# A change to a kernel

A Trainium2 kernel in raw Bass. Each change is traced through the code before it is run; then its result is given, and at the end why.

## The inputs

The reference program's inputs, by name, type and shape:

~~~text
x: float32 [3125, 64]
src: int32 [103125]
dst: int32 [103125]
edge_attr_64: float32 [103125, 64]
L0_gnn_enc_node_w: float32 [64, 64]
L0_gnn_enc_node_b: float32 [64]
L0_gnn_enc_edge_w: float32 [64, 64]
L0_gnn_enc_edge_b: float32 [64]
L0_gnn_ln_g: float32 [4, 64]
L0_gnn_ln_b: float32 [4, 64]
L0_gnn_mlp1_w: float32 [4, 64, 128]
L0_gnn_mlp1_b: float32 [4, 128]
L0_gnn_mlp_ln_g: float32 [4, 128]
L0_gnn_mlp_ln_b: float32 [4, 128]
L0_gnn_mlp2_w: float32 [4, 128, 64]
L0_gnn_mlp2_b: float32 [4, 64]
L0_gnn_t: float32 [4]
~~~

## The kernel

This version passes the check below. Parts that the changes do not touch are left out, as marked.

~~~python
import concourse.bass as bass
from concourse import mybir
from contextlib import ExitStack
P = 128
F = 64
HID = 128
LAYERS = 4
NODES = 3125
EDGES = 103125
NT = -(-NODES // P)
NP_ROWS = NT * P
HALVES = 2
CH = 1024
KT = CH // P
BANK = 512
SLOTS = 3
XS = 4
SQ = 32
NSQ = CH // SQ
FB = F // SQ
NSTORE = P // SQ
EA = -(-EDGES // HALVES)
EB = EDGES - EA
COLS = -(-EA // BANK) * BANK
NBLK = -(-COLS // CH)
TAIL = [512, 512, 256, 128, 128]
WIDTHS = [CH] * ((COLS - sum(TAIL)) // CH) + TAIL
STARTS = [sum(WIDTHS[:_c]) for _c in range(len(WIDTHS))]
NCH = len(WIDTHS)
ROWS = P // HALVES
RC = COLS // ROWS
SKIP = (COLS - EA) // P
BOUNDARY_ROW = NBLK * CH * HALVES
ZERO_ROW = BOUNDARY_ROW + 1
TABLE_ROWS = BOUNDARY_ROW + 2
EPS_MSG = 1e-7
LN_EPS = 1e-5
BIG = 1.5e38
FAR = 1 << 20
GROUPS = [(0, 3), (3, 4), (7, 4), (11, 4), (15, 4), (19, 4), (23, 2)]
NG = len(GROUPS)
TG = 4
H0_GROUPS = [(0, 7), (7, 7), (14, 7), (21, 4)]
KEY_SLOTS = 3
KEEP_CHUNKS = 2
KEEP_SLOTS = 2
NKEEP = -(-NCH // KEEP_CHUNKS)
GB = 5
PIECES_1H = NT // GB
SPLIT = 2
PARTS = [(0, SPLIT), (SPLIT, PIECES_1H)]
HOT_SLOTS = 2
BIT_SLOTS = 3
FIRST_CHOSEN = [c for c in range(NCH) if c % 2 == 0 and 4 <= c <= 48]
CHOSEN = [c for c in range(NCH) if c < 2 or (c % 2 == 0 or c % 8 == 5) and 4 <= c <= 48]
BUILD_SLOT = {0: 50, 1: 52}
BANKS = sorted(set(FIRST_CHOSEN + CHOSEN), key=lambda c: BUILD_SLOT.get(c, c))
BANK_SLOTS = [BUILD_SLOT.get(c, c) for c in BANKS]
NB1H = len(BANKS)
PART_SCALE = [2.0 ** 14, 2.0 ** 13, 2.0 ** 11, 2.0 ** 7, 2.0 ** -1]
BANK_COLS = HALVES * BANK
SUB = NB1H * BANK_COLS // P
assert ROWS * RC == COLS and sum(n for _, n in GROUPS) == NT and sum(n for _, n in H0_GROUPS) == NT
def width(c):
    return WIDTHS[c]
def tiles(c):
    return width(c) // P
def first_tile(c):
    return SKIP if c == 0 else 0
def chosen(layer):
    return FIRST_CHOSEN if layer == 0 else CHOSEN
def bank_of(c):
    return BANKS.index(c)
def bank_built_for(slot):
    return BANK_SLOTS.index(slot) if slot in BANK_SLOTS else None
def pieces_before(layer, c):
    past = len(FIRST_CHOSEN) + (layer - 1) * len(CHOSEN) if layer > 0 else 0
    return PIECES_1H * (past + sum(k < c for k in chosen(layer)))
def hot_slot(c):
    return CHOSEN.index(c) % HOT_SLOTS
def loads_before(layer, c):
    per_layer = sum(hot_slot(k) == hot_slot(c) for k in CHOSEN)
    return (layer - 1) * per_layer + CHOSEN.index(c) // HOT_SLOTS
def gathered_tiles(layer, c):
    return BANK // P if c in chosen(layer) else tiles(c)
def block_of(c):
    return STARTS[c] // CH, STARTS[c] % CH
def keep_chunks(b):
    return range(b * KEEP_CHUNKS, min((b + 1) * KEEP_CHUNKS, NCH))
GATHERS_UP_TO = []
for _g in range(LAYERS * NCH):
    _c = _g % NCH
    GATHERS_UP_TO.append((GATHERS_UP_TO[_g - SLOTS] if _g >= SLOTS else 0) + HALVES * (gathered_tiles(_g // NCH, _c) - first_tile(_c)))
assert sum(WIDTHS) == COLS and NCH % SLOTS == 0 and NCH % 2 == 0 and NT % GB == 0 and SUB * P == NB1H * BANK_COLS
assert all(tiles(c) == KT for c in BANKS) and min(BANK_SLOTS) >= 4 and SKIP < BANK // P
def gnn_kernel(nc, x_nodes, x_t, dst_stream, src_tiles, src_banks, attr_t, enc_node_w, enc_node_b, enc_edge_w, enc_edge_b,
               ln_g, ln_b, mlp1, mlp_ln_g, mlp_ln_b, mlp2_w, mlp2_b, t_in,
# ... lines 98 to 100 left out
    ALU, ACT, AX = mybir.AluOpType, mybir.ActivationFunctionType, mybir.AxisListType
# ... lines 102 to 104 left out
    z_rows = z_table.rearrange("(t p) f -> p t f", p=P)
    rows_by_chunk = rows_table[0:BOUNDARY_ROW, :].rearrange("(c b i h) (f e) -> c (h f) i b e", c=NBLK, i=SQ, h=HALVES, f=FB)
    with ExitStack() as ctx:
        def sb(name, shape, dt=f32):
            return ctx.enter_context(nc.sbuf_tensor(name, shape, dt))
        def slots(name, n, shape, dt=f32):
            return [sb(f"{name}{s}", shape, dt) for s in range(n)]
        def sem(name):
            return ctx.enter_context(nc.semaphore(name))
        def sems(name, n):
            return [sem(f"{name}{s}") for s in range(n)]
        ident = sb("ident", [P, P])
        ones = sb("ones", [P, P])
        eps_col = sb("eps_col", [P, 1])
        enc_edge2 = sb("enc_edge2", [P, P])
        edge_bias = sb("edge_bias", [P, 1])
        enc_node = sb("enc_node", [F + 1, F])
        w1 = sb("w1", [F + 1, LAYERS, HID])
        w2 = sb("w2", [HID, LAYERS, F])
        b2 = sb("b2", [P, LAYERS, F])
        w1_mean = sb("w1_mean", [F + 1, LAYERS])
        w2_mean = sb("w2_mean", [HID, LAYERS])
        b2_mean = sb("b2_mean", [P, LAYERS])
        g1c = sb("g1c", [HID, LAYERS])
        b1c = sb("b1c", [HID, LAYERS])
        lng = sb("lng", [P, LAYERS, F])
        lnb = sb("lnb", [P, LAYERS, F])
        tcol = sb("tcol", [P, LAYERS])
        keep8 = slots("keep", KEEP_SLOTS, [P, KEEP_CHUNKS * CH], u8)
        one_hot = sb("one_hot", [P, PIECES_1H, GB, BANK_COLS], fp8)
        z_parts = sb("z_parts", [P, NT, 3, F], bf16)
        scale_of = sb("scale_of", [P, NT])
        bit_value = sb("bit_value", [P, GB])
        lane_off = sb("lane_off", [P, 1])
        idx = sb("idx", [P, NBLK * KT * HALVES], i32)
        attr = slots("attr", SLOTS, [P, CH])
        gath = slots("gath", SLOTS, [P, KT * HALVES * F])
        msg = slots("msg", SLOTS, [P, CH])
        decay = slots("decay", SLOTS, [P, CH])
        top = slots("top", 2, [P, 1])
        state_all = sb("state_all", [P, 2, 2, CH])
        state = [state_all[:, s] for s in range(2)]
        rows_all = sb("rows_all", [P, 2, NSQ, 2, SQ])
        rows = [rows_all[:, s] for s in range(2)]
        below = state_all[:, :, :, :].rearrange("p a b c -> p (a b c)")[:, 0:NT * P].rearrange("p (t r) -> p t r", r=P)
# ... lines 150 to 160 left out
        BW = BANK_COLS // 4
        HOT_WORDS = PIECES_1H * GB * BANK_COLS // 4
        N_SHARED, N_AGG, N_BITS = 4 * TG * HID + 4 * TG * F, NT * 2 * F, (PIECES_1H + 1) * BW
# ... lines 164 to 166 left out
        hot = [one_hot, between[:, 0:HOT_WORDS].bitcast(fp8).rearrange("p (i k c) -> p i k c", i=PIECES_1H, k=GB)]
        def carve(at, n, inner):
            return shared[:, at:at + TG * inner * n].rearrange("p (s t e) -> p s t e", s=n, e=inner)
        hid_all, nb_all = carve(0, 2, HID), carve(4 * TG * HID, 2, F)
        hid, nb = [hid_all[:, s] for s in range(2)], [nb_all[:, s] for s in range(2)]
        hidT = [shared[:, (2 + s) * TG * HID:(3 + s) * TG * HID] for s in range(2)]
        z_rest = shared[:, 0:NT * F].rearrange("p (t f) -> p t f", f=F)
        bits_now = [shared[:, 0:N_BITS], between[:, N_SHARED + N_AGG:N_SHARED + N_AGG + N_BITS], sb("bits_third", [P, N_BITS])[:, :]]
        bits_words = [b.bitcast(i32) for b in bits_now]
        lane_bytes = [b[:, PIECES_1H * BW:(PIECES_1H + 1) * BW].bitcast(u8) for b in bits_now]
        lane_bits = [shared[:, (PIECES_1H + 1) * BW:(PIECES_1H + 1 + GB) * BW].bitcast(i32),
                     x_sb[:, :, :].rearrange("p t f -> p (t f)")[:, 0:GB * BW].bitcast(i32)]
        lane_miss = shared[:, (PIECES_1H + 1 + GB) * BW:(PIECES_1H + 2 + GB) * BW].bitcast(u8)
        node_in = slots("node_in", 2, [P, TG, F])
        inT = slots("inT", 2, [F + 1, TG * P])
        sq1 = [gath[1][:, s * TG * HID:(s + 1) * TG * HID].rearrange("p (t e) -> p t e", e=HID) for s in range(2)]
        sq2 = slots("sq2", 2, [P, TG, F])
        sq3 = [attr[2][:, s * TG * F:(s + 1) * TG * F].rearrange("p (t f) -> p t f", f=F) for s in range(2)]
        zn = slots("zn", 2, [P, TG, F])
        yn = [attr[s][:, 0:TG * F].rearrange("p (t f) -> p t f", f=F) for s in range(2)]
        var1, sd1, rstd1 = (slots(n, 2, [P, TG]) for n in ("var1", "sd1", "rstd1"))
        var2, sd2, rstd2 = (slots(n, 2, [P, TG]) for n in ("var2", "sd2", "rstd2"))
        var3, sd3, rstd3, mean3 = (slots(n, 2, [P, TG]) for n in ("var3", "sd3", "rstd3", "mean3"))
        agg_parts = agg.rearrange("p t (f q j) -> p t f q j", q=2, j=SQ)
        agg_flat = between[:, N_SHARED:N_SHARED + N_AGG]
        keys = agg_flat[:, 0:RC]
        key_rows = [agg_flat[:, (1 + i) % KEY_SLOTS * RC:((1 + i) % KEY_SLOTS + 1) * RC] for i in range(KEY_SLOTS)]
# ... lines 194 to 198 left out
        blk, five, power = (scratch[:, n * SUB:(n + 1) * SUB] for n in (3, 4, 5))
# ... lines 200 to 222 left out
        X = [ctx.enter_context(nc.psum_tensor(f"X{s}", [P, CH], f32)) for s in range(XS)]
# ... lines 224 to 227 left out
        def ends_at(layer):
            return X[(layer + 1) * NCH % XS][0:1, :]
        h0_bank = [in_bank[0], in_bank[1], hid_bank[0], hid_bank[1]]
        settled = sem("settled")
        x_landed, dst_landed, consts_landed, consts_set = sem("x_landed"), sem("dst_landed"), sem("consts_landed"), sem("consts_set")
        params_landed, t_landed, idx_landed, nodes_landed = sem("params_landed"), sem("t_landed"), sem("idx_landed"), sem("nodes_landed")
        pool_set, ident_set, zero_stored = sem("pool_set"), sem("ident_set"), sem("zero_stored")
        keep_ready, keep_stored, keep_landed = sem("keep_ready"), sem("keep_stored"), sems("keep_landed", KEEP_SLOTS)
        banks_landed, bits_steps, bits_ready, bits_stored = sem("banks_landed"), sem("bits_steps"), sem("bits_ready"), sem("bits_stored")
        bits_landed, off_lane, spread, built = sems("bits_landed", BIT_SLOTS), sem("off_lane"), sem("spread"), sem("built")
        used, hot_stored, hot_landed = sem("used"), sems("hot_stored", len(PARTS)), [sems(f"hot_landed{s}_", len(PARTS)) for s in range(HOT_SLOTS)]
        split_steps, z_split, attr_used = sem("split_steps"), sem("z_split"), sem("attr_used")
        keys_stored, prep = sem("keys_stored"), sem("prep")
        diag_ready, bounds_ready, h0_ready, h0_copied = sem("diag_ready"), sem("bounds_ready"), sem("h0_ready"), sem("h0_copied")
        rows_found, keys_gathered = sem("rows_found"), sems("keys_gathered", KEY_SLOTS)
        keys_counted, counted_under, pos_ready = sem("keys_counted"), sem("counted_under"), sem("pos_ready")
        centred, weights_ready = sem("centred"), sem("weights_ready")
        z_shifted, z_ready, z_stored = sem("z_shifted"), sem("z_ready"), sem("z_stored")
        attr_landed, gathered, stored = sems("attr_landed", SLOTS), sems("gathered", SLOTS), sems("stored", 2)
        x_ready, msg_ready, tm_ready, pen_ready = sem("x_ready"), sem("msg_ready"), sem("tm_ready"), sem("pen_ready")
        first_max, run_max, last_max, shifted = sem("first_max"), sem("run_max"), sem("last_max"), sem("shifted")
        above_ready, exp_ready, below_ready, decay_ready = sem("above_ready"), sem("exp_ready"), sem("below_ready"), sem("decay_ready")
        weighted, den_ready, num_ready = sem("weighted"), sem("den_ready"), sem("num_ready")
        den_turned, rows_ready = sem("den_turned"), sem("rows_ready")
        ends_t, ends_shifted, ends_exped, ends_step = sem("ends_t"), sem("ends_shifted"), sem("ends_exped"), sem("ends_step")
        ends_ready, ends_stored = sem("ends_ready"), sem("ends_stored")
        agg_gathered = sems("agg_gathered", NG)
        nb_ready = sem("nb_ready")
        node_step, in_ready, in_t, in_copied = sem("node_step"), sem("in_ready"), sem("in_t"), sem("in_copied")
# ... lines 257 to 262 left out
        N_X, N_DST, N_CONST, N_PARAM = 3, 6, 3, 7
        PREP_CHUNKS = range(1, 1 + NT)
        @block.sync
        def _(sp):
            sp.dma_start(enc_node[0:F, :], enc_node_w).then_inc(x_landed, 16)
            sp.dma_start(enc_node[F:F + 1, :], enc_node_b).then_inc(x_landed, 16)
            sp.dma_start(xT[0:F, :], x_t).then_inc(x_landed, 16)
            for h in range(HALVES):
                sp.dma_start(dnow[h * ROWS:(h + 1) * ROWS, :], dst_now[h]).then_inc(dst_landed, 16)
                sp.dma_start(dbef[h * ROWS:(h + 1) * ROWS, :], dst_before[h]).then_inc(dst_landed, 16)
                sp.dma_start(last_i[:, h:h + 1], dst_stream[h:h + 1, COLS:COLS + 1].broadcast_to([P, 1])).then_inc(dst_landed, 16)
            sp.dma_start(idx[:, :], src_tiles).then_inc(idx_landed, 16)
            sp.wait_ge(consts_set, 1)
            for h in range(HALVES):
                sp.dma_start(enc_edge2[h * F:(h + 1) * F, h * F:(h + 1) * F], enc_edge_w).then_inc(consts_landed, 16)
            sp.dma_start(edge_bias[:, :], enc_edge_b).then_inc(consts_landed, 16)
            def load_attr(g):
                if g >= SLOTS:
                    sp.wait_ge(attr_used, g - SLOTS + 1)
                c = g % NCH
                blk, at = block_of(c)
                sp.dma_start(attr[g % SLOTS][:, 0:width(c)], attr_t[blk * P:(blk + 1) * P, at:at + width(c)])\
                    .then_inc(attr_landed[g % SLOTS], 16)
            def load_keep(k):
                layer, b = k // NKEEP, k % NKEEP
                if k >= KEEP_SLOTS:
                    layer_was, b_was = (k - KEEP_SLOTS) // NKEEP, (k - KEEP_SLOTS) % NKEEP
                    sp.wait_ge(pen_ready, layer_was * NCH + keep_chunks(b_was)[-1] + 1)
                at = STARTS[keep_chunks(b)[0]]
                n = sum(width(c) for c in keep_chunks(b))
                for h in range(HALVES):
                    sp.dma_start(keep8[k % KEEP_SLOTS][h * F:(h + 1) * F, 0:n],
                                 keep_stream[h][:, at:at + n].broadcast_to([F, n])).then_inc(keep_landed[k % KEEP_SLOTS], 16)
            def store_rows(layer, c, parts):
                g = layer * NCH + c
                blk, at = block_of(c)
                b0 = at // SQ
                n = NSQ - b0 if layer == 0 and c == NCH - 1 else width(c) // SQ
                sp.wait_ge(rows_ready, g + 1)
                for a in parts:
                    sp.dma_start(rows_by_chunk[blk, a, :, b0:b0 + n, :],
                                 rows[g % 2][a * SQ:(a + 1) * SQ, 0:n].rearrange("i b q j -> i b (q j)")).then_inc(stored[g % 2], 16)
            def load_bits(n):
                if n == 0:
                    sp.wait_ge(bits_stored, 16)
                    sp.wait_ge(z_split, 1)
                if n >= BIT_SLOTS:
                    sp.wait_ge(built, (n - BIT_SLOTS + 1) * PIECES_1H)
                sp.dma_start(bits_now[n % BIT_SLOTS].bitcast(u8).rearrange("p (r c) -> p r c", c=BANK_COLS),
                             bits_dram[:, n * BANK_COLS:(n + 1) * BANK_COLS].unsqueeze(0)
                             .broadcast_to([P, PIECES_1H + 1, BANK_COLS])).then_inc(bits_landed[n % BIT_SLOTS], 16)
            def store_part(n, part):
                a, b = PARTS[part]
                sp.wait_ge(built, n * PIECES_1H + b)
                sp.dma_start(one_hot_dram[n * P:(n + 1) * P, a:b], one_hot[:, a:b]).then_inc(hot_stored[part], 16)
            load_attr(0)
            sp.wait_ge(consts_set, 4)
            sp.wait_ge(keep_ready, 1)
            for h in range(HALVES):
                sp.dma_start(keep_stream[h][:, 0:COLS].rearrange("o (r c) -> (o r) c", c=RC),
                             keepc[h * ROWS:(h + 1) * ROWS, :]).then_inc(keep_stored, 16)
            for i, (t, n) in enumerate(H0_GROUPS):
                sp.wait_ge(h0_copied, i + 1)
                sp.dma_start(z_rows[:, t:t + n, :], z_sb[:, t:t + n, :]).then_inc(z_stored, 16)
            sp.wait_ge(keep_stored, 16 * HALVES)
            load_keep(0)
            sp.dma_start(tcol[:, :], t_in.broadcast_to([P, LAYERS])).then_inc(t_landed, 16)
            sp.wait_ge(keep_ready, 2)
            sp.dma_start(keys_dram, keys).then_inc(keys_stored, 16)
            load_attr(1)
            load_attr(2)
            for k in range(1, KEEP_SLOTS):
                load_keep(k)
            sp.wait_ge(rows_found, 1)
            sp.dma_start(src_i, src_banks).then_inc(banks_landed, 16)
            sp.wait_ge(bits_ready, 1)
            sp.dma_start(bits_dram.rearrange("r (q c) -> q r c", c=SUB), bits).then_inc(bits_stored, 16)
            load_bits(0)
            for n in range(1, BIT_SLOTS):
                load_bits(n)
            sp.dma_start(w1[:, :, :], mlp1).then_inc(params_landed, 16)
            sp.dma_start(w2[:, :, :], mlp2_w).then_inc(params_landed, 16)
            sp.dma_start(b2[:, :, :], mlp2_b.broadcast_to([P, LAYERS, F])).then_inc(params_landed, 16)
            sp.dma_start(g1c[:, :], mlp_ln_g).then_inc(params_landed, 16)
            sp.dma_start(b1c[:, :], mlp_ln_b).then_inc(params_landed, 16)
            sp.dma_start(lng[:, :, :], ln_g.broadcast_to([P, LAYERS, F])).then_inc(params_landed, 16)
            sp.dma_start(lnb[:, :, :], ln_b.broadcast_to([P, LAYERS, F])).then_inc(params_landed, 16)
            sp.dma_start(rows_table[ZERO_ROW:ZERO_ROW + 1, :], zero_row[:, :]).then_inc(zero_stored, 16)
            loaded = 3
            for layer in range(LAYERS):
                for c in range(NCH):
                    g = layer * NCH + c
                    if c % KEEP_CHUNKS == 0 and c < NCH - KEEP_CHUNKS and layer * NKEEP + c // KEEP_CHUNKS >= 1:
                        load_keep(layer * NKEEP + c // KEEP_CHUNKS + KEEP_SLOTS - 1)
                    while loaded <= min(g + SLOTS + 2, (layer + 1) * NCH + SLOTS - 1, LAYERS * NCH - 1):
                        load_attr(loaded)
                        loaded += 1
                    if layer == 0:
                        for part in (1, 0):
                            n = bank_built_for(c + 2 + (part == 0))
                            if n is not None:
                                store_part(n, part)
                        n = bank_built_for(c + 2)
                        if n is not None and n + BIT_SLOTS < NB1H:
                            load_bits(n + BIT_SLOTS)
                    if layer == LAYERS - 1 and c == 0:
                        sp.wait_ge(built, NB1H * PIECES_1H)
                        sp.dma_start(x_sb[:, :, :], x_nodes).then_inc(nodes_landed, 16)
                    store_rows(layer, c, range(NSTORE if c < NCH - 1 else NSTORE // 2))
                sp.wait_ge(ends_ready, layer + 1)
                sp.dma_start(rows_table[BOUNDARY_ROW:BOUNDARY_ROW + 1, :],
# ... lines 374 to 389 left out
        def _(pool):
# ... lines 391 to 398 left out
            def settle():
                pool.sem_inc(settled, 1)
            def gather_keys(i):
                if i == 0:
                    pool.wait_ge(rows_found, 1)
                    pool.wait_ge(keys_stored, 16)
                if i >= KEY_SLOTS:
                    pool.wait_ge(keys_counted, i - KEY_SLOTS + 1)
                settle()
                pool.indirect_dma_start(out=key_rows[i % KEY_SLOTS], out_offset=None, in_=keys_dram,
                                        in_offset=bass.IndirectOffsetOnAxis(ap=row_i[:, i:i + 1], axis=0))\
                    .then_inc(keys_gathered[i % KEY_SLOTS], 16)
            for layer in range(LAYERS):
# ... lines 412 to 416 left out
                for c in range(NCH):
                    g = layer * NCH + c
                    s = g % SLOTS
                    if g >= SLOTS:
                        pool.wait_ge(x_ready, g - SLOTS + 1)
                    settle()
                    for n in range(first_tile(c) * HALVES, gathered_tiles(layer, c) * HALVES):
                        col = STARTS[c] // P * HALVES + n
                        pool.indirect_dma_start(out=gath[s][:, n * F:(n + 1) * F], out_offset=None, in_=z_table,
                                                in_offset=bass.IndirectOffsetOnAxis(ap=idx[:, col:col + 1], axis=0))\
                            .then_inc(gathered[s], 16)
                    if layer == 0 and c in PREP_CHUNKS:
                        gather_keys(c - PREP_CHUNKS[0])
                pool.wait_ge(stored[0], 16 * NSTORE * ((layer + 1) * NCH // 2 + ((layer + 1) * NCH) % 2))
                pool.wait_ge(stored[1], 16 * NSTORE * ((layer + 1) * NCH // 2))
                pool.wait_ge(ends_stored, 16 * (layer + 1))
                if layer == 0:
# ... lines 434 to 442 left out
        def _(pe):
            pe.wait_ge(x_landed, 16 * N_X)
            pe.wait_ge(consts_set, 3)
            for i, (t0, n) in enumerate(H0_GROUPS):
                for t in range(t0, t0 + n):
                    last = nc.tensor.matmul(h0_bank[i][:, (t - t0) * F:(t - t0 + 1) * F], xT[:, t * P:(t + 1) * P],
                                            enc_node[:, :], start=True, stop=True)
                last.then_inc(h0_ready, 1)
            pe.wait_ge(diag_ready, 1)
            nc.tensor.matmul(conv_bank[0][:, 0:P], ones[:, :], diag[:, :], start=True, stop=True).then_inc(bounds_ready, 1)
            pe.wait_ge(consts_landed, 16 * N_CONST)
            pe.wait_ge(pool_set, 2)
            pe.wait_ge(h0_copied, len(H0_GROUPS))
            def edge_product(layer, c):
                g = layer * NCH + c
                s = g % SLOTS
                pe.wait_ge(attr_landed[s], 16 * (g // SLOTS + 1))
                if g >= XS:
                    pe.wait_ge(num_ready, g - XS + 1)
                for b in range(0, width(c), BANK):
                    last = nc.tensor.matmul(X[g % XS][:, b:b + BANK], enc_edge2[:, :], attr[s][:, b:b + BANK],
                                            start=True, stop=False)
                last.then_inc(attr_used, 1)
            def add_by_one_hot(layer, c, part):
                x = X[(layer * NCH + c) % XS]
                if part == 0 and c == chosen(layer)[0]:
                    pe.wait_ge(z_split, layer + 1)
                if layer == 0:
                    bank = one_hot
                else:
                    bank = hot[hot_slot(c)]
                    pe.wait_ge(hot_landed[hot_slot(c)][part], 16 * (loads_before(layer, c) + 1))
                for i in range(*PARTS[part]):
                    if layer == 0:
                        pe.wait_ge(built, bank_of(c) * PIECES_1H + i + 1)
                    for k in range(GB):
                        for third in range(3):
                            for h in range(HALVES):
                                last = nc.tensor.matmul(x[h * F:(h + 1) * F, BANK:CH], z_parts[:, i * GB + k, third, :],
                                                        bank[:, i, k, h * BANK:(h + 1) * BANK], start=False,
                                                        stop=(i * GB + k == NT - 1 and third == 2))
                    last.then_inc(used, 1)
            def add_rows(layer, c):
                g = layer * NCH + c
                s = g % SLOTS
                pe.wait_ge(gathered[s], 16 * GATHERS_UP_TO[g])
                for k in range(gathered_tiles(layer, c)):
                    last = nc.tensor.matmul(X[g % XS][:, k * P:(k + 1) * P], gath[s][:, k * P:(k + 1) * P], ident[:, :],
                                            is_transpose=True, start=False,
                                            stop=((k + 1) * P % BANK == 0 or k + 1 == tiles(c)))
                last.then_inc(x_ready, 1)
            def turn_z(q, i, n):
                if q >= 2:
                    pe.wait_ge(in_copied, q - 1)
                for k in range(n):
                    nc.tensor.matmul(in_bank[q % 2][0:F, k * P:(k + 1) * P], z_sb[:, GROUPS[i][0] + k, :], ident[:, :],
                                     is_transpose=True, start=k == 0, stop=False)
            def turn_in(q, n):
                pe.wait_ge(in_ready, q + 1)
                for k in range(n):
                    last = nc.tensor.matmul(in_bank[q % 2][0:F, k * P:(k + 1) * P], node_in[q % 2][:, k, :], ident[:, :],
                                            is_transpose=True, start=False, stop=k == n - 1)
                last.then_inc(in_t, 1)
            def hidden(q, i, n, layer):
                pe.wait_ge(in_copied, q + 1)
                for k in range(n):
                    last = nc.tensor.matmul(hid_bank[q % 2][:, k * HID:(k + 1) * HID], inT[q % 2][:, k * P:(k + 1) * P],
                                            w1[:, layer, :], start=True, stop=True)
                last.then_inc(hidden_ready, 1)
            def turn_hid(q, i, n):
                pe.wait_ge(hid_ready, q + 1)
                for k in range(n):
                    last = nc.tensor.transpose(turn_bank[q % 2][:, k * P:(k + 1) * P], hid[q % 2][:, k, :], ident[:, :])
                last.then_inc(hid_t, 1)
            def convolve(q, i, n, layer):
                pe.wait_ge(hid_copied, q + 1)
                for k in range(n):
                    last = nc.tensor.matmul(conv_bank[q % 2][:, k * F:(k + 1) * F], hidT[q % 2][:, k * P:(k + 1) * P],
                                            w2[:, layer, :], start=True, stop=True)
                last.then_inc(conv_ready, 1)
            for layer in range(LAYERS):
                if layer > 0:
                    pe.wait_ge(h_added, layer * NG)
                edge_product(layer, 0)
                edge_product(layer, 1)
# ... lines 528 to 543 left out
                w = width(NCH - 1)
                pe.wait_ge(last_max, g + 1)
                pe.wait_ge(num_ready, g - XS + 2)
                nc.tensor.matmul(ends_at(layer)[:, 0:P], top[g % 2][:, :], ident[:, :], start=True, stop=True).then_inc(ends_t, 1)
                pe.wait_ge(num_ready, g + 1)
                for n in range(2):
                    last = nc.tensor.matmul(ends_at(layer)[:, (n + 1) * P:(n + 2) * P], state[g % 2][:, n, w - 1:w], ident[:, :],
                                            start=True, stop=True)
                last.then_inc(ends_t, 1)
                pe.wait_ge(ends_ready, layer + 1)
                if layer == 0:
                    pe.wait_ge(weights_ready, 1)
                turn_z(layer * NG, 0, GROUPS[0][1])
                for i in range(NG + 1):
# ... lines 558 to 569 left out
        def _(act):
            def penalties(layer, c):
                g = layer * NCH + c
                s = g % SLOTS
                w = width(c)
                k, at = layer * NKEEP + c // KEEP_CHUNKS, STARTS[c] - STARTS[c - c % KEEP_CHUNKS]
                act.wait_ge(keep_landed[k % KEEP_SLOTS], 16 * HALVES * (k // KEEP_SLOTS + 1))
                if g >= SLOTS:
                    act.wait_ge(num_ready, g - SLOTS + 1)
                nc.scalar.activation(decay[s][:, 0:w], keep8[k % KEEP_SLOTS][:, at:at + w], ACT.Copy,
                                     scale=BIG, bias=-BIG).then_inc(pen_ready, 1)
            def messages(layer, c):
                g = layer * NCH + c
                s = g % SLOTS
                w = width(c)
                act.wait_ge(x_ready, g + 1)
                if g >= SLOTS:
                    act.wait_ge(weighted, g - SLOTS + 1)
                nc.scalar.activation(msg[s][:, 0:w], X[g % XS][:, 0:w], ACT.Relu, bias=edge_bias[:, :]).then_inc(msg_ready, 1)
                act.wait_ge(msg_ready, g + 1)
                nc.scalar.activation(X[g % XS][:, 0:w], msg[s][:, 0:w], ACT.Copy, scale=tcol[:, layer:layer + 1])\
                    .then_inc(tm_ready, 1)
# ... lines 592 to 604 left out
            def spread_lanes(n, ks):
                if ks[0] == 0:
                    act.wait_ge(bits_landed[n % BIT_SLOTS], 16 * (n // BIT_SLOTS + 1))
                    if n > 0:
                        act.wait_ge(spread, GB * n)
                    nc.scalar.activation(lane_miss, lane_bytes[n % BIT_SLOTS], ACT.Abs, bias=lane_off[:, :]).then_inc(off_lane, 1)
                    act.wait_ge(off_lane, n + 1)
                    if n > 1:
                        act.wait_ge(built, (n - 1) * PIECES_1H)
                for k in ks:
                    nc.scalar.activation(lane_bits[n % 2][:, k * BW:(k + 1) * BW].bitcast(u8), lane_miss, ACT.Relu,
                                         bias=bit_value[:, k:k + 1], scale=-float(4 << k)).then_inc(spread, 1)
            def count_keys(i):
                if i == 0:
                    act.wait_ge(rows_found, 1)
                act.wait_ge(keys_gathered[i % KEY_SLOTS], 16 * (i // KEY_SLOTS + 1))
                if i > 0:
                    act.wait_ge(keys_counted, i)
                nc.scalar.activation(junk[:, :], key_rows[i % KEY_SLOTS], ACT.Sign, scale=-1.0, bias=query_under[:, i:i + 1],
                                     accum_out=cnt_eq[:, i:i + 1]).then_inc(counted_under, 1)
                act.wait_ge(counted_under, i + 1)
                nc.scalar.activation(junk[:, :], key_rows[i % KEY_SLOTS], ACT.Sign, scale=-1.0, bias=query_over[:, i:i + 1],
                                     accum_out=cnt_le[:, i:i + 1]).then_inc(keys_counted, 1)
            def load_part(layer, j, part):
# ... lines 629 to 631 left out
                if j >= HOT_SLOTS:
                    act.wait_ge(used, pieces_before(layer, CHOSEN[j - HOT_SLOTS]) + b)
                else:
                    act.wait_ge(used, pieces_before(layer, 0))
# ... lines 636 to 640 left out
            def denominators(layer, i):
                t, n = GROUPS[i]
                act.wait_ge(agg_gathered[i], 16 * n * (layer + 1))
                nc.scalar.activation(nb[(layer * NG + i) % 2][:, 0:n, :].rearrange("p t (f j) -> p t f j", f=FB),
                                     agg_parts[:, t:t + n, :, 0, :], ACT.Copy, bias=1e-16)\
                    .then_inc(nb_ready, 1)
            def copy_in(q, n):
                act.wait_ge(in_t, q + 1)
                nc.scalar.activation(inT[q % 2][0:F, 0:n * P], in_bank[q % 2][0:F, 0:n * P], ACT.Copy).then_inc(in_copied, 1)
            def square_hidden(q, n):
                act.wait_ge(hidden_ready, q + 1)
                for k in range(n):
                    last = nc.scalar.activation(sq1[q % 2][:, k, :], hid_bank[q % 2][:, k * HID:(k + 1) * HID], ACT.Square,
                                                accum_out=var1[q % 2][:, k:k + 1])
                last.then_inc(var1_ready, 1)
            def square_h(q, t, n):
                act.wait_ge(h_added, q + 1)
                for k in range(n):
                    last = nc.scalar.activation(sq2[q % 2][:, k, :], h_sb[:, t + k, :], ACT.Square, accum_out=var2[q % 2][:, k:k + 1])
                last.then_inc(var2_ready, 1)
            def deviation(count, ready, var, sd, n, scale, done):
                act.wait_ge(ready, count)
                nc.scalar.activation(sd[:, 0:n], var[:, 0:n], ACT.Sqrt, bias=eps_col[:, :], scale=scale).then_inc(done, 1)
            def copy_hid(q, n, layer):
                act.wait_ge(hid_t, q + 1)
                nc.scalar.activation(hidT[q % 2][:, 0:n * P], turn_bank[q % 2][:, 0:n * P], ACT.Relu,
                                     bias=b1c[:, layer:layer + 1], scale=g1c[:, layer:layer + 1]).then_inc(hid_copied, 1)
            def clip_z(q, t, n):
                act.wait_ge(z_shifted, q + 1)
                nc.scalar.activation(z_sb[:, t:t + n, :], zn[q % 2][:, 0:n, :], ACT.Relu).then_inc(z_ready, 1)
            def square_y(i, n):
                act.wait_ge(y_ready, i + 1)
                for k in range(n):
                    last = nc.scalar.activation(sq3[i % 2][:, k, :], yn[i % 2][:, k, :], ACT.Square, accum_out=var3[i % 2][:, k:k + 1])
                last.then_inc(var3_ready, 1)
            def write_out(i, t, n):
                act.wait_ge(rstd3_ready, i + 1)
                for k in range(n):
                    last = nc.scalar.activation(x_sb[:, t + k, :], yn[i % 2][:, k, :], ACT.Copy, scale=rstd3[i % 2][:, k:k + 1])
                last.then_inc(fin_ready, 1)
            for i, (t, n) in enumerate(H0_GROUPS):
                act.wait_ge(h0_ready, i + 1)
                nc.scalar.activation(z_sb[:, t:t + n, :], h0_bank[i][:, 0:n * F].rearrange("p (t f) -> p t f", f=F), ACT.Copy)\
                    .then_inc(h0_copied, 1)
            act.wait_ge(consts_landed, 16 * N_CONST)
            act.wait_ge(consts_set, 5)
            for layer in range(LAYERS):
# ... lines 688 to 725 left out
                for a in range(NSTORE // 2, NSTORE):
                    act.dma_start(rows_by_chunk[blk, a, :, b0:b0 + n, :],
                                  rows[g % 2][a * SQ:(a + 1) * SQ, 0:n].rearrange("i b q j -> i b (q j)")).then_inc(stored[g % 2], 16)
                nc.scalar.activation(sd3[0][:, 0:1], eps_col[:, :], ACT.Sqrt)
                if layer == 0:
# ... lines 731 to 758 left out
        def _(dve):
            v = nc.vector
            class Steps:
                def __init__(self, s, n=0):
                    self.s, self.n = s, n
                def mark(self, ins):
                    self.n += 1
                    ins.then_inc(self.s, 1)
                def wait(self):
                    dve.wait_ge(self.s, self.n)
                def link(self, ins):
                    self.mark(ins)
                    self.wait()
            v.memset(enc_edge2[:, :], 0.0).then_inc(consts_set, 1)
            v.memset(ones[:, :], 1.0).then_inc(consts_set, 1)
            v.memset(xT[F:F + 1, :], 1.0).then_inc(consts_set, 1)
# ... lines 775 to 812 left out
            p.link(v.tensor_scalar(row_f[:, :], row_f[:, :], float(ROWS - 1), None, ALU.add))
            v.tensor_copy(row_i[:, :], row_f[:, :]).then_inc(rows_found, 1)
            def turn_state(layer, c, q, done):
                g = layer * NCH + c
                w = width(c)
                v.transpose(rows[g % 2][:, 0:w // SQ, q, :], state[g % 2][:, q, 0:w].rearrange("p (b j) -> p b j", j=SQ))\
                    .then_inc(done, 1)
# ... lines 820 to 849 left out
            def numerator_sums(layer, c):
# ... lines 851 to 853 left out
                if g >= 2:
                    dve.wait_ge(stored[g % 2], 16 * NSTORE * (g // 2))
                turn_state(layer, c, 0, den_turned)
                dve.wait_ge(weighted, g + 1)
# ... lines 858 to 865 left out
            def softmax_sums(layer, c):
                running_max(layer, c)
                if c == NCH - 1:
                    ends_maxima(layer)
                if c > 0:
                    numerator_sums(layer, c - 1)
                denominator_sums(layer, c)
                if c == NCH - 1:
                    numerator_sums(layer, c)
            def split_z(layer):
                if layer == 0:
                    dve.wait_ge(h0_copied, len(H0_GROUPS))
                    dve.wait_ge(prep, p.n)
                else:
                    dve.wait_ge(z_ready, layer * NG)
                d = Steps(split_steps, layer * 4)
                d.link(v.tensor_tensor(z_rest, z_sb[:, :, :], scale_of[:, :].unsqueeze(2).broadcast_to([P, NT, F]), ALU.mult))
                d.link(v.tensor_copy(z_parts[:, :, 0, :], z_rest))
                d.link(v.tensor_tensor(z_rest, z_rest, z_parts[:, :, 0, :], ALU.subtract))
                d.link(v.tensor_copy(z_parts[:, :, 1, :], z_rest))
                v.tensor_tensor(z_parts[:, :, 2, :], z_rest, z_parts[:, :, 1, :], ALU.subtract).then_inc(z_split, 1)
# ... lines 887 to 922 left out
            def find_positions():
                dve.wait_ge(keys_counted, NT)
                dve.wait_ge(rows_found, 1)
                p.link(v.tensor_tensor(cnt_eq[:, :], cnt_le[:, :], cnt_eq[:, :], ALU.subtract))
                p.mark(v.tensor_scalar(cnt_eq[:, :], cnt_eq[:, :], 1.0, None, ALU.min))
# ... lines 928 to 959 left out
            def ends_maxima(layer):
                at = ends_at(layer)
                dve.wait_ge(ends_t, 2 * layer + 1)
                ns.mark(v.tensor_copy(ends[:, 0:F], at[:, 0:F]))
                ns.link(v.tensor_scalar(ends[:, F:P], at[:, F:P], pen_same[0:1, :], None, ALU.add))
                ns.link(v.tensor_tensor(ends_max[:, :], ends[:, 0:F], ends[:, F:P], ALU.max))
                ns.mark(v.tensor_tensor(ends_shift[:, 0:F], ends[:, 0:F], ends_max[:, :], ALU.subtract))
                v.tensor_tensor(ends_shift[:, F:P], ends[:, F:P], ends_max[:, :], ALU.subtract).then_inc(ends_shifted, 1)
            def merge_ends(layer):
                at = ends_at(layer)
                dve.wait_ge(ends_t, 2 * layer + 2)
                dve.wait_ge(ends_exped, layer + 1)
                ns.mark(v.tensor_tensor(ends_w[:, 0, :], at[:, P:2 * P], ends_exp[:, :], ALU.mult))
                ns.link(v.tensor_tensor(ends_w[:, 1, :], at[:, 2 * P:3 * P], ends_exp[:, :], ALU.mult))
                v.tensor_tensor(ends_row[:, :, :, :].rearrange("o f q j -> o q f j"),
                                ends_w[:, :, 0:F].rearrange("o q (f j) -> o q f j", f=FB),
                                ends_w[:, :, F:P].rearrange("o q (f j) -> o q f j", f=FB), ALU.add).then_inc(ends_ready, 1)
            def root(count, ready, sd, rstd, n):
                dve.wait_ge(ready, count)
                ns.link(v.reciprocal(rstd[:, 0:n], sd[:, 0:n]))
            def scaled(dst, src, rstd, n, size):
                return v.tensor_tensor(dst, src, rstd[:, 0:n].unsqueeze(2).broadcast_to([P, n, size]), ALU.mult)
# ... lines 982 to 1057 left out
def kernel(x, src, dst, edge_attr_64, L0_gnn_enc_node_w, L0_gnn_enc_node_b, L0_gnn_enc_edge_w, L0_gnn_enc_edge_b,
# ... lines 1059 to 1063 left out
    def arr(a):
        return np.asarray(a)
    x, src, dst, attr = arr(x), arr(src), arr(dst), arr(edge_attr_64)
    x_pad = np.zeros((NP_ROWS, F), x.dtype)
    x_pad[:NODES] = x
    def streams(a, front):
        s = np.zeros((HALVES, front + COLS) + a.shape[1:], a.dtype)
        s[0, front + COLS - EA:] = a[:EA]
        s[1, front + COLS - EB:] = a[EA:][::-1]
        return s
    def chunked(a):
        s = np.zeros((HALVES, NBLK * CH) + a.shape[2:], a.dtype)
        s[:, :COLS] = a
        return s.reshape((HALVES, NBLK) + ((CH,) if a.ndim > 2 else (KT, P)) + a.shape[2:])
    dst_s = streams(dst, 1)
    dst_s[0, :1 + COLS - EA] = -1
    dst_s[1, :1 + COLS - EB] = FAR
    dst_s[0, 0], dst_s[1, 0] = -2, 2 * FAR
    src_s = chunked(streams(src, 0)).transpose(3, 1, 2, 0).reshape(P, NBLK * KT * HALVES)
    src_b = np.stack([streams(src, 0)[:, c * CH + BANK:(c + 1) * CH] for c in BANKS]).reshape(P, SUB)
    attr_s = chunked(streams(attr, 0)).transpose(1, 0, 3, 2).reshape(NBLK * P, CH)
    nxt = list(range(1, LAYERS)) + [0]
    mlp1 = np.concatenate([arr(L0_gnn_mlp1_w), arr(L0_gnn_mlp1_b)[:, None, :]], axis=1)
    arrays = {
        "x_nodes": x_pad.reshape(NT, P, F).transpose(1, 0, 2),
        "x_t": x_pad.T,
        "dst_stream": dst_s,
        "src_tiles": src_s,
        "src_banks": src_b,
        "attr_t": attr_s,
        "enc_node_w": arr(L0_gnn_enc_node_w),
        "enc_node_b": arr(L0_gnn_enc_node_b).reshape(1, F),
        "enc_edge_w": arr(L0_gnn_enc_edge_w),
        "enc_edge_b": np.concatenate([arr(L0_gnn_enc_edge_b)] * HALVES).reshape(P, 1),
        "ln_g": arr(L0_gnn_ln_g)[nxt].reshape(1, LAYERS, F),
        "ln_b": arr(L0_gnn_ln_b)[nxt].reshape(1, LAYERS, F),
# ... lines 1100 to 1108 left out
    args = [nc.dram_tensor(k, a.shape, mybir.dt.from_np(a.dtype), kind="ExternalInput").ap() for k, a in arrays.items()]
    f32 = mybir.dt.float32
    args.append(nc.dram_tensor("z_table", (NP_ROWS, F), f32).ap())
    args.append(nc.dram_tensor("rows_table", (TABLE_ROWS, 2 * F), f32).ap())
    args.append(nc.dram_tensor("keep_dram", (HALVES, COLS), mybir.dt.uint8).ap())
    args.append(nc.dram_tensor("keys_dram", (P, RC), f32).ap())
    args.append(nc.dram_tensor("bits_dram", (PIECES_1H + 1, NB1H * BANK_COLS), mybir.dt.uint8).ap())
    args.append(nc.dram_tensor("one_hot_dram", (NB1H * P, PIECES_1H, GB, BANK_COLS), mybir.dt.float8e5).ap())
    args.append(nc.dram_tensor("y_out", (NODES, F), f32, kind="ExternalOutput").ap())
# ... lines 1118 to 1121 left out
~~~

## The check

Each version is built for the chip and then run in the instruction-level simulator with its race detector on. The run must end, and the outputs must be finite and agree with the reference within bounds. A version can fail by a data race, a semaphore race, a deadlock, NaN or inf, wrong values, a read of memory that it has not written, or a refusal by the build. The simulator fills memory that was never written with NaN and refuses most reads of bytes that still belong to an earlier tile.

## Change 1, to the kernel above

~~~diff
--- before.py
+++ after.py
@@ -50,9 +50,11 @@
 SPLIT = 2
 PARTS = [(0, SPLIT), (SPLIT, PIECES_1H)]
 HOT_SLOTS = 2
+PAIR_SLOTS = 2
+PAIRS = NCH // 2
 BIT_SLOTS = 3
-FIRST_CHOSEN = [c for c in range(NCH) if c % 2 == 0 and 4 <= c <= 48]
-CHOSEN = [c for c in range(NCH) if c < 2 or (c % 2 == 0 or c % 8 == 5) and 4 <= c <= 48]
+FIRST_CHOSEN = [c for c in range(NCH) if (c % 2 == 0 or c % 8 == 5 or c in (17, 33)) and 4 <= c <= 48]
+CHOSEN = [c for c in range(NCH) if c < 2 or (c % 2 == 0 or c % 8 == 5 or c in (17, 33)) and 4 <= c <= 48]
 BUILD_SLOT = {0: 50, 1: 52}
 BANKS = sorted(set(FIRST_CHOSEN + CHOSEN), key=lambda c: BUILD_SLOT.get(c, c))
 BANK_SLOTS = [BUILD_SLOT.get(c, c) for c in BANKS]
@@ -85,6 +87,12 @@
     return BANK // P if c in chosen(layer) else tiles(c)
 def block_of(c):
     return STARTS[c] // CH, STARTS[c] % CH
+def attr_cols(c):
+    return HALVES * min(width(c), BANK)
+def attr_at(c):
+    return attr_cols(c - 1) if c % 2 else 0
+def attr_parts(c):
+    return P if width(c) == CH else F
 def keep_chunks(b):
     return range(b * KEEP_CHUNKS, min((b + 1) * KEEP_CHUNKS, NCH))
 GATHERS_UP_TO = []
@@ -116,7 +124,7 @@
         ident = sb("ident", [P, P])
         ones = sb("ones", [P, P])
         eps_col = sb("eps_col", [P, 1])
-        enc_edge2 = sb("enc_edge2", [P, P])
+        enc_edge2 = sb("enc_edge2", [P, F])
         edge_bias = sb("edge_bias", [P, 1])
         enc_node = sb("enc_node", [F + 1, F])
         w1 = sb("w1", [F + 1, LAYERS, HID])
@@ -137,7 +145,7 @@
         bit_value = sb("bit_value", [P, GB])
         lane_off = sb("lane_off", [P, 1])
         idx = sb("idx", [P, NBLK * KT * HALVES], i32)
-        attr = slots("attr", SLOTS, [P, CH])
+        attr = slots("attr", PAIR_SLOTS, [P, 2 * CH])
         gath = slots("gath", SLOTS, [P, KT * HALVES * F])
         msg = slots("msg", SLOTS, [P, CH])
         decay = slots("decay", SLOTS, [P, CH])
@@ -181,7 +189,7 @@
         inT = slots("inT", 2, [F + 1, TG * P])
         sq1 = [gath[1][:, s * TG * HID:(s + 1) * TG * HID].rearrange("p (t e) -> p t e", e=HID) for s in range(2)]
         sq2 = slots("sq2", 2, [P, TG, F])
-        sq3 = [attr[2][:, s * TG * F:(s + 1) * TG * F].rearrange("p (t f) -> p t f", f=F) for s in range(2)]
+        sq3 = [attr[s][:, CH:CH + TG * F].rearrange("p (t f) -> p t f", f=F) for s in range(2)]
         zn = slots("zn", 2, [P, TG, F])
         yn = [attr[s][:, 0:TG * F].rearrange("p (t f) -> p t f", f=F) for s in range(2)]
         var1, sd1, rstd1 = (slots(n, 2, [P, TG]) for n in ("var1", "sd1", "rstd1"))
@@ -243,7 +251,7 @@
         keys_counted, counted_under, pos_ready = sem("keys_counted"), sem("counted_under"), sem("pos_ready")
         centred, weights_ready = sem("centred"), sem("weights_ready")
         z_shifted, z_ready, z_stored = sem("z_shifted"), sem("z_ready"), sem("z_stored")
-        attr_landed, gathered, stored = sems("attr_landed", SLOTS), sems("gathered", SLOTS), sems("stored", 2)
+        attr_landed, gathered, stored = sems("attr_landed", PAIR_SLOTS), sems("gathered", SLOTS), sems("stored", 2)
         x_ready, msg_ready, tm_ready, pen_ready = sem("x_ready"), sem("msg_ready"), sem("tm_ready"), sem("pen_ready")
         first_max, run_max, last_max, shifted = sem("first_max"), sem("run_max"), sem("last_max"), sem("shifted")
         above_ready, exp_ready, below_ready, decay_ready = sem("above_ready"), sem("exp_ready"), sem("below_ready"), sem("decay_ready")
@@ -274,15 +282,15 @@
             sp.dma_start(idx[:, :], src_tiles).then_inc(idx_landed, 16)
             sp.wait_ge(consts_set, 1)
             for h in range(HALVES):
-                sp.dma_start(enc_edge2[h * F:(h + 1) * F, h * F:(h + 1) * F], enc_edge_w).then_inc(consts_landed, 16)
+                sp.dma_start(enc_edge2[h * F:(h + 1) * F, :], enc_edge_w).then_inc(consts_landed, 16)
             sp.dma_start(edge_bias[:, :], enc_edge_b).then_inc(consts_landed, 16)
-            def load_attr(g):
-                if g >= SLOTS:
-                    sp.wait_ge(attr_used, g - SLOTS + 1)
-                c = g % NCH
-                blk, at = block_of(c)
-                sp.dma_start(attr[g % SLOTS][:, 0:width(c)], attr_t[blk * P:(blk + 1) * P, at:at + width(c)])\
-                    .then_inc(attr_landed[g % SLOTS], 16)
+            def load_attr_pair(k):
+                if k >= PAIR_SLOTS:
+                    sp.wait_ge(attr_used, 2 * (k - PAIR_SLOTS + 1))
+                c = k % PAIRS * 2
+                parts, n = attr_parts(c), attr_at(c + 1) + attr_cols(c + 1)
+                sp.dma_start(attr[k % PAIR_SLOTS][0:parts, 0:n], attr_t[k % PAIRS * P:k % PAIRS * P + parts, 0:n])\
+                    .then_inc(attr_landed[k % PAIR_SLOTS], 16)
             def load_keep(k):
                 layer, b = k // NKEEP, k % NKEEP
                 if k >= KEEP_SLOTS:
@@ -315,7 +323,7 @@
                 a, b = PARTS[part]
                 sp.wait_ge(built, n * PIECES_1H + b)
                 sp.dma_start(one_hot_dram[n * P:(n + 1) * P, a:b], one_hot[:, a:b]).then_inc(hot_stored[part], 16)
-            load_attr(0)
+            load_attr_pair(0)
             sp.wait_ge(consts_set, 4)
             sp.wait_ge(keep_ready, 1)
             for h in range(HALVES):
@@ -329,8 +337,7 @@
             sp.dma_start(tcol[:, :], t_in.broadcast_to([P, LAYERS])).then_inc(t_landed, 16)
             sp.wait_ge(keep_ready, 2)
             sp.dma_start(keys_dram, keys).then_inc(keys_stored, 16)
-            load_attr(1)
-            load_attr(2)
+            load_attr_pair(1)
             for k in range(1, KEEP_SLOTS):
                 load_keep(k)
             sp.wait_ge(rows_found, 1)
@@ -348,14 +355,16 @@
             sp.dma_start(lng[:, :, :], ln_g.broadcast_to([P, LAYERS, F])).then_inc(params_landed, 16)
             sp.dma_start(lnb[:, :, :], ln_b.broadcast_to([P, LAYERS, F])).then_inc(params_landed, 16)
             sp.dma_start(rows_table[ZERO_ROW:ZERO_ROW + 1, :], zero_row[:, :]).then_inc(zero_stored, 16)
-            loaded = 3
+            loaded = PAIR_SLOTS
             for layer in range(LAYERS):
                 for c in range(NCH):
                     g = layer * NCH + c
-                    if c % KEEP_CHUNKS == 0 and c < NCH - KEEP_CHUNKS and layer * NKEEP + c // KEEP_CHUNKS >= 1:
-                        load_keep(layer * NKEEP + c // KEEP_CHUNKS + KEEP_SLOTS - 1)
-                    while loaded <= min(g + SLOTS + 2, (layer + 1) * NCH + SLOTS - 1, LAYERS * NCH - 1):
-                        load_attr(loaded)
+                    if c == 0 and layer > 0:
+                        load_keep(layer * NKEEP + KEEP_SLOTS - 1)
+                    if (c + 1) % KEEP_CHUNKS == 0 and c + 1 < NCH - KEEP_CHUNKS:
+                        load_keep(layer * NKEEP + (c + 1) // KEEP_CHUNKS + KEEP_SLOTS - 1)
+                    while loaded <= min((g + 5) // 2, (layer + 1) * PAIRS + PAIR_SLOTS - 1, LAYERS * PAIRS - 1):
+                        load_attr_pair(loaded)
                         loaded += 1
                     if layer == 0:
                         for part in (1, 0):
@@ -455,13 +464,16 @@
             pe.wait_ge(h0_copied, len(H0_GROUPS))
             def edge_product(layer, c):
                 g = layer * NCH + c
-                s = g % SLOTS
-                pe.wait_ge(attr_landed[s], 16 * (g // SLOTS + 1))
+                k = g // 2
+                s, at = k % PAIR_SLOTS, attr_at(c)
+                pe.wait_ge(attr_landed[s], 16 * (k // PAIR_SLOTS + 1))
                 if g >= XS:
                     pe.wait_ge(num_ready, g - XS + 1)
-                for b in range(0, width(c), BANK):
-                    last = nc.tensor.matmul(X[g % XS][:, b:b + BANK], enc_edge2[:, :], attr[s][:, b:b + BANK],
-                                            start=True, stop=False)
+                w = min(width(c), BANK)
+                for b in range(-(-width(c) // BANK)):
+                    for h in range(HALVES):
+                        last = nc.tensor.matmul(X[g % XS][h * F:(h + 1) * F, b * BANK:b * BANK + w], enc_edge2[b * F:(b + 1) * F, :],
+                                                attr[s][b * F:(b + 1) * F, at + h * w:at + (h + 1) * w], start=True, stop=False)
                 last.then_inc(attr_used, 1)
             def add_by_one_hot(layer, c, part):
                 x = X[(layer * NCH + c) % XS]
@@ -1081,7 +1093,14 @@
     dst_s[0, 0], dst_s[1, 0] = -2, 2 * FAR
     src_s = chunked(streams(src, 0)).transpose(3, 1, 2, 0).reshape(P, NBLK * KT * HALVES)
     src_b = np.stack([streams(src, 0)[:, c * CH + BANK:(c + 1) * CH] for c in BANKS]).reshape(P, SUB)
-    attr_s = chunked(streams(attr, 0)).transpose(1, 0, 3, 2).reshape(NBLK * P, CH)
+    attr_h = streams(attr, 0)
+    attr_s = np.zeros((PAIRS * P, 2 * CH), attr.dtype)
+    for c in range(NCH):
+        row, at, w = c // 2 * P, attr_at(c), min(width(c), BANK)
+        for b in range(attr_parts(c) // F):
+            for h in range(HALVES):
+                attr_s[row + b * F:row + (b + 1) * F, at + h * w:at + (h + 1) * w] = \
+                    attr_h[h, STARTS[c] + b * BANK:STARTS[c] + b * BANK + w].T
     nxt = list(range(1, LAYERS)) + [0]
     mlp1 = np.concatenate([arr(L0_gnn_mlp1_w), arr(L0_gnn_mlp1_b)[:, None, :]], axis=1)
     arrays = {
~~~

### Trace

1. The diff in order.
- Constants: `PAIR_SLOTS = 2`, `PAIRS`; 17 and 33 join both chosen lists, and `c % 8 == 5` joins `FIRST_CHOSEN`.
- `attr_cols`, `attr_at`, `attr_parts`: column layout and partition count of a chunk.
- `enc_edge2`: [128, 128] becomes [128, 64]. `attr`: three [128, 1024] become two [128, 2048].
- `sq3` moves from `attr[2]` to `attr[s][:, CH:CH + 256]`.
- `attr_landed`: two semaphores.
- SP: the weight goes to both halves; `load_attr_pair`; new preloads; `load_keep` moves one chunk earlier.
- PE: `edge_product` becomes 64x64 products.
- Host: `attr_s` is packed by pairs.

2. Constants. EA = 51563, COLS = 101 * 512 = 51712, and (51712 - 1536)/1024 = 49 wide chunks, so NCH = 54 and PAIRS = 27. `FIRST_CHOSEN` has 23 evens + 6 (5, 13, ..., 45) + 2 = 31 entries; `CHOSEN` has 33; BANKS has 33. SUB = 33 * 1024 / 128 = 264, so `SUB * P == NB1H * BANK_COLS` holds. All banks are 1024 wide and the smallest slot is 4. `bits_dram` and `one_hot_dram` are sized from NB1H. `src_b` reshapes 33 * 2 * 512 = 33792 values to [128, 264].

3. Do the packing and the reads agree? Chunks 0 to 48: `attr_cols` = 1024, two per 2048-wide row block. Chunk 0: b = 0 fills rows 0:64 with h = 0 at 0:512 and h = 1 at 512:1024; b = 1 fills rows 64:128 with the stream columns 512 further on. PE reads `attr[s][b * F:(b + 1) * F, at + h * w:at + (h + 1) * w]`, the same places. Pair 24 (chunks 48, 49): `parts` = 128, n = 2048; chunk 49 has one b and reads rows 0:64. Pair 25 (512, 256): parts 64, n = 1024 + 512 = 1536; chunk 51 reads 1024:1536. Pair 26 (128, 128): n = 512; chunk 53 reads 256:512. `attr_t` is [3456, 2048], and pair 26 ends at row 3392. Every byte read has been loaded.

4. Are the products legal and equal? Each has 64 contraction rows at partition 0 or 64, 64 output columns at partition 0 or 64, and N up to 512, one bank. Output half h is `enc_edge_w.T` times that half's attributes, which the old block diagonal gave. `start=True` clears one bank in the quadrants written; the two h products own quadrants 0-1 and 2-3, so neither clears the other's bits. Could two row tiles meet in one bank? The Trainium skill's PSUM page says different row tiles may not access one bank at the same time. Here row tile b writes only bank b of X, and consecutive products sharing a bank share the row tile. Later one-hot and transpose products take all 128 rows, and matmuls start and complete in program order. Closed.

5. Weights: `sp.wait_ge(consts_set, 1)` precedes the two DMAs into `enc_edge2[h * F:(h + 1) * F, :]`, and with `edge_bias` these still make N_CONST = 3 increments of 16. PE waits for 48 before its first edge product.

6. Attribute reuse. Pair k waits for `attr_used` >= 2(k - 1). Pair 2 waits for 2 (chunks 0, 1), pair 3 for 4, pair 107 for 212 (pair 105 covers chunks 210, 211). `attr_used` rises once per chunk, on the last of in-order matmuls. `attr_landed[s]` reaches 16 * (k // 2 + 1); a slot's next load starts only after its previous landing was consumed, so no two loads share a count in flight.

7. Could SP now block too early? The old loop at g needed `attr_used` >= g + 3. The new one loads pair (g + 5)//2: for odd g it needs g + 3, for even g, g + 2. At g = 0: 2; g = 1: 4; g = 51: pair 28 needs 54. Old g = 51 loaded 56 and needed 54. At g = 54, pair 29 needs 56, less than the old 57. The wait is never stricter. The last layer caps at pair 107.

8. `load_keep`: at c = 1 it loads k = 2, waiting for `pen_ready` >= 2; c = 25 loads k = 14 and waits for 26; c = 49 loads k = 26 and waits for 50. At c = 0 of a later layer it loads layer * 27 + 1 as before. Block layer * 27 was not loaded by the old printed loop either, so its load lies in the omitted lines. Each wait covers the last reader of the slot. New demand: penalty g must finish before `store_rows(g)`. `penalties` asks for `num_ready` of g - 2 and a keep block already loaded, nothing from store g, and rows g need that decay anyhow.

9. Could that earlier wait hold back a bank store that ACT needs? At odd c it precedes part 1 of slot c + 2 and part 0 of slot c + 3. Slot c itself needs only the preceding slot's stores, issued by iteration c - 2. `spread_lanes(n)` waits for bank n - 2 built and its bits, loaded at slot(n - 3) - 2. For slot c + 3 these come from earlier iterations. The order inside the ACT loop is left out, so this closes only as far as the printed lines go.

10. Extra layer-0 banks. Slot 5 was already built and stored in layer 0; now PE uses it too. `add_by_one_hot` waits `built >= bank_of(c) * PIECES_1H + i + 1`, derived from BANKS. `used` totals come from `pieces_before` with 31 then 33 per layer; `loads_before` gives 17 loads on hot slot 0 and 16 on slot 1, matching the parity of `CHOSEN.index`. Consecutive slots 16, 17, 18 repeat the shape 4, 5, 6. X for chunk 5 needs only `num_ready` >= 2, so SP waiting at c = 3 for slot 6 is the c = 2 wait for slot 5 shifted by one. `GATHERS_UP_TO` and the Pool loop both use `gathered_tiles`, so chunk 17 gathers 8 instead of 16 on both sides. The wait in `build_part` is left out.

11. `sq3` and `yn`: columns 1024:1280 and 0:256 of `attr[s]`, disjoint. They serve the final output; no load follows pair 107, and its products precede `num_ready` and `h_added`, on which that stage hangs. The stage's order in `nodes` is left out, but `square_y` waits `y_ready`.

12. Space: `attr` grows 4 KiB per partition and `enc_edge2` shrinks 256 B. The total and the size of `scratch`, whose strips SUB enlarges from 248 to 264, are in omitted lines, so no sum can be formed.

13. Weighing: no printed line shows a fault. The riskiest new access is the second slot's reuse by `load_attr_pair`, closed by `sp.wait_ge(attr_used, 2 * (k - PAIR_SLOTS + 1))`. The residue is space and the unseen bank builder. The forecast is that the version passes.

Verdict before the run: it passes the check (chance of passing: 77 in 100).

### Result

The version failed with a data race.

~~~text
PsumBankConflict: PSUM bank conflict (core 0): PE WRITE(X3) and the earlier DVE READ(X3) both use PSUM bank 6, partitions 0-31, and nothing orders them: the earlier instruction is DVE instruction #35 and engine PE is only synchronized with DVE instructions through #23.
Prior Instruction I-37643 : DVE TensorTensor wait:S[bounds_ready]>=1 out=[dt.float32@state_all_set:[[4096, 128], [1, 3200]]] in=[dt.float32@X3_set:[[1024, 128], [0, 25], [1, 128]], dt.float32@query_set:[[25, 128], [1, 25], [0, 128]]] op=AluOpType.is_le  update:S[prep]++1
Current Instruction I-9474 :  PE Matmult wait:S[attr_landed1]>=16 out=[dt.float32@X3_set:[[1024, 64], [1, 512]]] in=[dt.float32@attr1_set+1024:[[2048, 64], [1, 512]], dt.float32@enc_edge2_set:[[64, 64], [1, 64]]] start_tensor_calc=True stop_tensor_calc=False tile_size=(64, 64) tile_position=(0, 0) 
~~~

## Trying a fix

The message says that a PE write to X3, bank 6, is unordered against DVE instruction #35, an `is_le` that waits for `bounds_ready` and reads columns 0:128 of X3. PE knows the DVE only through #23. The write waits for `attr_landed1` >= 16 and reads attr1 from offset 1024: `edge_product(0, 3)`, with k = 1, s = 1, at = 1024. Its `num_ready` wait starts at g = XS = 4. Before the change, chunk 3 was loaded in the layer loop, after `sp.wait_ge(rows_found, 1)`, so its landing carried that order. Now `load_attr_pair(1)` brings it with chunk 2 before that wait. The repair must order the first edge product into X3 after the comparison. A PE wait there leaves chunk 2 and the preload alone. Chunks 0 to 2 use X0 to X2, whose printed early readers `h0_copied` covers.

~~~diff
--- before.py
+++ after.py
@@ -468,4 +468,6 @@
                 s, at = k % PAIR_SLOTS, attr_at(c)
                 pe.wait_ge(attr_landed[s], 16 * (k // PAIR_SLOTS + 1))
+                if g == XS - 1:
+                    pe.wait_ge(rows_found, 1)
                 if g >= XS:
                     pe.wait_ge(num_ready, g - XS + 1)
~~~

`rows_found` rises once, on the DVE copy into `row_i`, which likely comes from the sums of that comparison, so the wait covers #35. It needs no later PE work by the printed lines, so no deadlock is expected, and no space or count changes. The old chain also passed `bits_ready`; a left-out PSUM read between the two would still race. Faults in the added banks or the enlarged strips of `scratch` could also have been hidden. Passing is more likely than not. Chance of passing: 77 in 100.

The patched version passed the check.

The run confirms that the wait on `rows_found` orders chunk 3's write after the DVE read; the patched version was not run on a chip. It cures the fault and adds little: chunk 3 waits for the row search, as its load did in the passing kernel. `load_attr_pair(1)` could instead follow `sp.wait_ge(rows_found, 1)`, holding chunk 2 back too. That `rows_found` follows the comparison's sums, and `h0_copied` covers X0 to X2, are guesses at left-out lines.

## Why change 1 failed

A PE write and another engine's read of the same PSUM bank and quadrant must be ordered against each other; the rule is in the Trainium skill's PSUM page. Here the read must come first, since it needs the bounds that the write replaces. Before the change, SP's `sp.wait_ge(rows_found, 1)` ahead of `load_attr(3)` gave this order.

A chip would be exposed too. By that page, overlapping accesses raise `PSUM_COLLISION` and corrupt reads, and a PE write that came first would replace the bounds.

The trace in hindsight. Step 7 was true in its counts but too narrow. It asked only "Could SP now block too early?" and closed on "The wait is never stricter". A weaker or earlier load was assumed harmless. No step listed what the old load's position had ordered. Step 6 checked the reuse of `attr`, not the order of the writes to X. Step 4 asked about bank conflicts only between PE products, not against DVE. Step 13 was false where it said "no printed line shows a fault" and called the reuse of the second `attr` slot the riskiest new access.

The printed code showed the risk. Four X buffers of [128, 1024] fp32 take two banks each, so they fill all 8 banks and `conv_bank` must share one. PE writes the bounds there, and no printed PE wait guards DVE's read of them before the edge products. Among the first chunks of the four X buffers, only chunk 3 had its load behind `sp.wait_ge(rows_found, 1)`; chunks 0 to 2 were loaded before it in the passing kernel too. That points to X3, though the line binding `conv_bank` is left out.

The counts in steps 2, 3, 6 and 8 hold.

To carry over. When loads are merged or hoisted, list every wait on the issuing queue that the load now precedes, and check whether the consumer relied on that wait for another buffer, such as a PSUM bank it overwrites.
